# A change to a kernel

A Trainium2 kernel in Tile for eight cores. Each change is traced through the code before it is run; then its result is given, and at the end why.

## The inputs

From the reference program:

~~~python
kernel_name = 'mk_prb_d1_jaxref_r8_58dbd1'
~~~

The reference program's inputs, by name, type and shape, before any split over the cores:

~~~text
L0_attn_x: bfloat16 [16, 512, 128]
L0_attn_ln_g: bfloat16 [128]
L0_attn_ln_b: bfloat16 [128]
L0_attn_Wq: bfloat16 [128, 128]
L0_attn_bq: bfloat16 [128]
L0_attn_Wk: bfloat16 [128, 128]
L0_attn_bk: bfloat16 [128]
L0_attn_Wv: bfloat16 [128, 128]
L0_attn_bv: bfloat16 [128]
L0_ffn_router_w: bfloat16 [8, 128]
L0_ffn_expert_bias: bfloat16 [8]
L0_ffn_w1: bfloat16 [8, 256, 128]
L0_ffn_w3: bfloat16 [8, 256, 128]
L0_ffn_w2: bfloat16 [8, 128, 256]
L0_ffn_sw1: bfloat16 [2, 256, 128]
L0_ffn_sw3: bfloat16 [2, 256, 128]
L0_ffn_sw2: bfloat16 [2, 128, 256]
~~~

## The kernel

This version passes the check below. Parts that the changes do not touch are left out, as marked.

~~~python
import ml_dtypes
import numpy as np
from concourse import mybir
import concourse.bass as bass
F32 = mybir.dt.float32
BF = mybir.dt.bfloat16
I32 = mybir.dt.int32
U32 = mybir.dt.uint32
AF = mybir.ActivationFunctionType
ALU = mybir.AluOpType
AX = mybir.AxisListType
EPS = 1e-5
SHIFT = 60.0
SAFE_BOUND = 132.0
NT = 23
def input_shard_spec():
    return {"L0_attn_x": (("core_a", "core_b", "hbm"), None, None)}
def _consts():
    p = np.arange(128)
    ident = np.eye(128)
    blockones = (p[:, None] // 8 == np.arange(16)[None, :]).astype(np.float64)
    sel = np.zeros((128, 64))
# ... lines 23 to 25 left out
    before = (p[:, None] < p[None, :]).astype(np.float64)
    row = np.tile(p[None, :].astype(np.float64), (128, 1))
# ... lines 28 to 37 left out
    iota = np.tile(np.arange(8, dtype=np.float32)[None, :], (128, 1))
    e = np.arange(8)
    before8 = np.tile((e[None, :] < e[:, None]).astype(np.float32).reshape(1, 64), (128, 1))
    iota24 = np.tile(np.arange(24, dtype=np.float32)[None, :], (128, 1))
# ... lines 42 to 45 left out
def kernel(tc, ins, outs):
# ... lines 47 to 52 left out
    xn_d = nc.dram_tensor("xn_dram", [1024, 128], BF)
    y_d = nc.dram_tensor("y_dram", [128 * NT, 128], F32)
    with tc.sbuf_pool(name="sb", bufs=1) as sb, tc.sbuf_pool(name="work", bufs=2) as wk, tc.sbuf_pool(
        name="pp", bufs=15
    ) as pp, tc.sbuf_pool(name="wp", bufs=4) as wpool, tc.sbuf_pool(name="gp", bufs=3) as gp, tc.psum_pool(name="psS", bufs=3) as psS, tc.psum_pool(name="psB", bufs=1) as psB:
        x_sb = sb.tile([128, 2, 4, 128], BF, name="x_sb")
        for b in range(2):
            nc.sync.dma_start(out=x_sb[:, b], in_=x[b].rearrange("(p j) d -> p j d", p=128))
        bfc = sb.tile([128, 976], BF, name="bfc")
        nc.scalar.dma_start(out=bfc[:, 0:208], in_=bfc_d[:, 0:208])
        fc = sb.tile([128, 237], F32, name="fc")
        ident, blk, sel = bfc[:, 0:128], bfc[:, 128:144], bfc[:, 144:208]
        before, row128 = bfc[:, 208:336], bfc[:, 336:464]
# ... lines 66 to 69 left out
        w1s = sb.tile([128, 4, 128], BF, name="w1s")
        w3s = sb.tile([128, 4, 128], BF, name="w3s")
        w2s = sb.tile([128, 2, 2, 128], BF, name="w2s")
        wcat = sb.tile([128, 3, 16, 128], BF, name="wcat")
        xg = sb.tile([128, 24, 128], BF, name="xg")
        w2r = xg[:, 0:16].rearrange("p (a e) d -> p a e d", a=2)
        wts = {}
        xrT = sb.tile([128, 2, 512], BF, name="xrT")
        wqkv = sb.tile([128, 3, 128], BF, name="wqkv")
        def tload(dst, src):
            nc.sync.dma_start(out=dst, in_=src, transpose=True)
        tload(w1s[:].rearrange("p t h -> p (t h)"), ins["L0_ffn_sw1"].rearrange("e h d -> (e h) d"))
        for i, n in enumerate(("L0_attn_Wq", "L0_attn_Wk", "L0_attn_Wv")):
            nc.sync.dma_start(out=wqkv[:, i], in_=ins[n][:, :])
        tload(xrT[:].rearrange("p b t -> p (b t)"), x.rearrange("b t d -> (b t) d"))
        nc.sync.dma_start(out=fc[:], in_=fc_d[:, :])
        nc.sync.dma_start(out=bfc[:, 208:464], in_=bfc_d[:, 208:464])
        def late_loads():
            tload(wcat[:, 0].rearrange("p t h -> p (t h)"), ins["L0_ffn_w1"].rearrange("e h d -> (e h) d"))
            tload(wcat[:, 1].rearrange("p t h -> p (t h)"), ins["L0_ffn_w3"].rearrange("e h d -> (e h) d"))
            tload(w2r.rearrange("p a e d -> p a (e d)"), ins["L0_ffn_w2"].rearrange("e d h -> (e d) h"))
            for a in range(2):
                nc.sync.dma_start(out=wcat[:, 2].rearrange("p (e a) d -> p a e d", a=2)[:, a], in_=w2r[:, a])
            nc.sync.dma_start(out=bfc[:, 464:976], in_=bfc_d[:, 464:976])
        def small_loads():
            tload(w3s[:].rearrange("p t h -> p (t h)"), ins["L0_ffn_sw3"].rearrange("e h d -> (e h) d"))
            tload(w2s[:].rearrange("p a e d -> p a (e d)"), ins["L0_ffn_sw2"].rearrange("e d h -> (e d) h"))
        vecs = sb.tile([128, 3], BF, name="vecs")
        for i, n in enumerate(("L0_attn_ln_g", "L0_attn_ln_b", "L0_attn_bq")):
            nc.gpsimd.dma_start(out=vecs[:, i : i + 1], in_=ins[n][:].rearrange("(p o) -> p o", o=1))
        bv = sb.tile([128, 128], BF, name="bv")
        nc.gpsimd.dma_start(
            out=bv[:], in_=ins["L0_attn_bv"][:].rearrange("(o p) -> o p", o=1).to_broadcast([128, 128])
        )
        rw_n = sb.tile([8, 128], BF, name="rw_n")
        nc.gpsimd.dma_start(out=rw_n[:], in_=ins["L0_ffn_router_w"][:, :])
        eb = sb.tile([128, 8], BF, name="eb")
        nc.gpsimd.dma_start(
            out=eb[:], in_=ins["L0_ffn_expert_bias"][:].rearrange("(o p) -> o p", o=1).to_broadcast([128, 8])
        )
        epsc = sb.tile([128, 1], F32, name="epsc")
        nc.vector.memset(epsc[:, 0:1], EPS)
        onesb = sb.tile([128, 128], BF, name="onesb")
        nc.vector.memset(onesb[:], 1.0)
        kg = sb.tile([128, 4, 2, 512], BF, name="kg")
        vp = sb.tile([128, 2, 4, 16, 32], BF, name="vp")
        def clear_v(b, eng):
            eng.memset(vp[:, b].rearrange("p k h c -> p (k h c)").bitcast(F32), 0.0)
            eng.memset(vp[:, b, :, :, 8:9], 1.0)
        clear_v(0, nc.vector)
        warm = sb.tile([128, 2], F32, name="warm")
        nc.scalar.activation(warm[:, 0:1], epsc[:, 0:1], AF.Sqrt)
        bc = lambda ap, sh: ap.to_broadcast(sh)
        mv = sb.tile([128, 2, 4, 2], F32, name="mv")
        rs = sb.tile([128, 2, 2, 4], F32, name="rs")
        xn = sb.tile([128, 2, 4, 128], BF, name="xn")
        xb = sb.tile([128, 2, 4, 128], BF, name="xb")
        xnT = sb.tile([128, 2, 512], BF, name="xnT")
        xaT = sb.tile([128, 2, 512], BF, name="xaT")
        sts = sb.tile([128, 2, 4, 6], F32, name="sts")
        def stat(b, j):
            nc.vector.bn_stats(sts[:, b, j], x_sb[:, b, j])
        def aggr(b, j):
            nc.vector.bn_aggr(mv[:, b, j], sts[:, b, j])
        ve = sb.tile([128, 2, 2, 4], F32, name="ve")
        mhalf = sb.tile([128, 8], F32, name="mhalf")
        nc.vector.memset(mhalf[:], -0.5)
        def var_eps(b, kind):
            if kind:
                nc.vector.tensor_scalar(ve[:, b, 1], mv[:, b, :, 1], 1.0 + EPS, EPS * EPS, ALU.mult, ALU.add)
            else:
                nc.vector.tensor_scalar(ve[:, b, 0], mv[:, b, :, 1], EPS, None, ALU.add)
        def rstd_pow(out_, in_):
            nc.gpsimd.tensor_tensor(out_, in_, mhalf[:, 0 : in_.shape[1]], ALU.pow)
        nmr = sb.tile([128, 2, 4], F32, name="nmr")
        def norm_rows(b, kind, js=range(4)):
            dst = (xn, xb)[kind]
            for j in js:
                rstd = rs[:, b, kind, j : j + 1]
                if b == 0:
                    nc.vector.tensor_scalar(
                        dst[:, b, j], x_sb[:, b, j], mv[:, b, j, 0:1], rstd, ALU.subtract, ALU.mult
                    )
                else:
                    nc.gpsimd.tensor_scalar(
                        dst[:, b, j], x_sb[:, b, j], rstd, nmr[:, kind, j : j + 1], ALU.mult, ALU.add
                    )
        tps = {}
        def norm_t(b, kind, tag):
            tp = tps[b, kind] = bank(tag, BF, "tp")
            for j in range(4):
                nc.tensor.transpose(tp[:, j * 128 : j * 128 + 128], (xn, xb)[kind][:, b, j], ident)
        def norm_evac(b, kind):
            if kind == 0:
                if b == 0:
                    nc.scalar.activation(xnT[:, b], tps[b, 0][:], AF.Copy)
                else:
                    nc.vector.tensor_copy(xnT[:, b], tps[b, 0][:])
            else:
                nc.vector.tensor_scalar(xaT[:, b], tps[b, 1][:], vecs[:, 0:1], vecs[:, 1:2], ALU.mult, ALU.add)
        def bank(tag, dtype=F32, name="bk"):
            return (psS if tag == "S" else psB).tile([128, 512], dtype, name=name, tag=tag)
        scr = sb.tile([128, 2048], BF, name="scr")
        ggs = sb.tile([128, 2, 4, 512], BF, name="ggs")
        def gate(dst, hp, w):
            th = scr[:].bitcast(F32).rearrange("p (a t) -> p a t", a=2)
            nc.scalar.activation(th[:, :, 0:w], hp[:, :, 0:w], AF.Tanh, scale=0.5)
            nc.vector.scalar_tensor_tensor(dst, th[:, :, 0:w], 1.0, hp[:, :, 0:w], ALU.add, ALU.mult)
        def shared_h1(b, pair):
            hp = psS.tile([128, 2, 512], F32, name="hp", tag="S")
            u = 2 * pair
            for i in range(2):
                nc.tensor.matmul(hp[:, i], lhsT=w1s[:, u + i], rhs=xnT[:, b], start=True, stop=True)
            if b == 0:
                nc.scalar.activation(ggs[:, b, u : u + 2], hp[:], AF.Silu)
            else:
                gate(ggs[:, b, u : u + 2], hp, 512)
        def shared_h3(b, u, tag):
            h3 = bank(tag, name="h3")
            nc.tensor.matmul(h3[:], lhsT=w3s[:, u], rhs=xnT[:, b], start=True, stop=True)
            nc.vector.tensor_tensor(ggs[:, b, u], h3[:], ggs[:, b, u], ALU.mult)
        base = sb.tile([128, 2, 4, 128], F32, name="base")
        def shared_w2(b, tag, qts=range(4)):
            fp = bank(tag, name="fp")
            for qt in qts:
                for u in range(4):
                    nc.tensor.matmul(
                        fp[:, qt * 128 : qt * 128 + 128],
                        lhsT=ggs[:, b, u, qt * 128 : qt * 128 + 128],
                        rhs=w2s[:, u % 2, u // 2],
                        start=(u == 0),
                        stop=(u == 3),
                    )
            bv_ = base[:, b].rearrange("p q d -> p (q d)")
            xv = x_sb[:, b].rearrange("p q d -> p (q d)")
            if b == 0:
                nc.vector.tensor_tensor(bv_, fp[:], xv, ALU.add)
            else:
                nc.vector.scalar_tensor_tensor(bv_, fp[:], 0.5, xv, ALU.mult, ALU.add)
        idx = sb.tile([128, 24], U32, name="idx")
        s_u = sb.tile([128, 2, 8], U32, name="s_u")
        wch = sb.tile([128, 2, 8], F32, name="wch")
        ek = sb.tile([1, 24], I32, name="ek")
        xgT, ggr = {}, {}
        gg1 = sb.tile([128, 2, 512], BF, name="gg1")
        ysb = sb.tile([128, 512], F32, name="ysb")
        yg = wcat[:, 0:2].rearrange("p m u d -> p (m u d)").bitcast(F32).rearrange("p (t c d) -> p t c d", t=8, c=2)
        def tiles(g):
            return range(4 * g, min(4 * g + 4, NT))
        def dispatch(g):
            for k in tiles(g):
                nc.gpsimd.indirect_dma_start(
                    out=xg[:, k],
                    out_offset=None,
                    in_=xn_d[:, :],
                    in_offset=bass.IndirectOffsetOnAxis(ap=idx[:, k : k + 1], axis=0),
                )
        def fetch(g):
            wts[g] = wpool.tile([128, 4, 3, 2, 128], BF, name="wt")
            for i, k in enumerate(tiles(g)):
                v = nc.values_load(
                    ek[0:1, k : k + 1],
                    engines=[mybir.EngineType.SP],
                    min_val=0,
                    max_val=14,
                    skip_runtime_bounds_check_because="clamped to 7 and doubled when computed",
                )
                nc.sync.dma_start(out=wts[g][:, i], in_=wcat[:, :, bass.ds(v, 2)])
        def turn(g):
            n = len(tiles(g))
            xgT[g] = gp.tile([128, 4, 128], BF, name="xgT")
            nc.sync.dma_start(
                out=xgT[g][:, 0:n], in_=xg[:, 4 * g : 4 * g + n].rearrange("p a d -> p (a d)"), transpose=True
            )
        def routed_h1(g):
            hp = psS.tile([128, 2, 512], F32, name="hp", tag="S")
            w = 128 * len(tiles(g))
            for h in range(2):
                for i, k in enumerate(tiles(g)):
                    nc.tensor.matmul(
                        hp[:, h, 128 * i : 128 * i + 128],
                        lhsT=wts[g][:, i, 0, h],
                        rhs=xgT[g][:, i],
                        start=True,
                        stop=True,
                    )
            ggr[g] = gg1
            gate(ggr[g][:, :, 0:w], hp, w)
        def routed_h3(g, h, tag):
            h3 = bank(tag, name="h3")
            w = 128 * len(tiles(g))
            for i, k in enumerate(tiles(g)):
                nc.tensor.matmul(
                    h3[:, 128 * i : 128 * i + 128], lhsT=wts[g][:, i, 1, h], rhs=xgT[g][:, i], start=True, stop=True
                )
            nc.vector.tensor_tensor(ggr[g][:, h, 0:w], h3[:, 0:w], ggr[g][:, h, 0:w], ALU.mult)
        def routed_w2(g, tag):
            yp = bank(tag, name="y")
            n = len(tiles(g))
            for i, k in enumerate(tiles(g)):
                for h in range(2):
                    nc.tensor.matmul(
                        yp[:, 128 * i : 128 * i + 128],
                        lhsT=ggr[g][:, h, 128 * i : 128 * i + 128],
                        rhs=wts[g][:, i, 2, h],
                        start=(h == 0),
                        stop=(h == 1),
                    )
            nc.vector.tensor_copy(ysb[:, 0 : 128 * n], yp[:, 0 : 128 * n])
            nc.sync.dma_start(
                out=y_d[512 * g : 512 * g + 128 * n, :].rearrange("(a p) d -> p a d", p=128),
                in_=ysb[:, 0 : 128 * n].rearrange("p (a d) -> p a d", d=128),
            )
        def collect(t):
            for c in range(2):
                nc.gpsimd.indirect_dma_start(
                    out=yg[:, t, c],
                    out_offset=None,
                    in_=y_d[:, :],
                    in_offset=bass.IndirectOffsetOnAxis(ap=s_u[:, c, t : t + 1], axis=0),
                )
        def combine(t):
            for c in range(2):
                bt = base[:, t // 4, t % 4]
                nc.vector.scalar_tensor_tensor(bt, yg[:, t, c], wch[:, c, t : t + 1], bt, ALU.mult, ALU.add)
        qT = sb.tile([128, 2, 512], BF, name="qT")
        qx = sb.tile([128, 3, 2, 512], BF, name="qx")
        kT = sb.tile([128, 2, 512], BF, name="kT")
        kc = sb.tile([128, 2, 512], BF, name="kc")
        nkb = sb.tile([128, 2], F32, name="nkb")
        def QG(g, b, cols, r):
            return qT[r, b, cols] if g == 0 else qx[r, g - 1, b, cols]
        ps = {}
        bqs = sb.tile([128, 1], F32, name="bqs")
        def q_part(b, tag):
            pq = bank(tag, name="pq")
            nc.tensor.matmul(pq[:], lhsT=wqkv[:, 0], rhs=xaT[:, b], start=True, stop=True)
            ps["q", b] = pq
        def q_evac(b):
            if b == 0:
                nc.scalar.activation(qT[:, b], ps["q", b][:], AF.Identity, bias=bqs[:], scale=8.0**-0.5)
            else:
                nc.vector.tensor_scalar(qT[:, b], ps["q", b][:], vecs[:, 2:3], 8.0**-0.5, ALU.add, ALU.mult)
        def q_copies(b):
            nc.sync.dma_start(out=qx[:, :, b], in_=qT[:, b].unsqueeze(1).to_broadcast([128, 3, 512]))
        def k_part(b, tag):
            pk = bank(tag, name="pk")
            nc.tensor.matmul(pk[:], lhsT=wqkv[:, 1], rhs=xaT[:, b], start=True, stop=True)
            ps["k", b] = pk
        def k_evac(b):
            nc.vector.tensor_scalar(
                kT[:, b], ps["k", b][:], 1.0, 0.0, ALU.mult, ALU.add, accum_out=nkb[:, b : b + 1]
            )
            nc.vector.tensor_scalar(nkb[:, b : b + 1], nkb[:, b : b + 1], -1.0 / 512, None, ALU.mult)
        def k_centre(b):
            eng = nc.vector if b else nc.gpsimd
            eng.tensor_scalar(kc[:, b], kT[:, b], 1.0, nkb[:, b : b + 1], ALU.mult, ALU.add)
        def k_mask(b, gs):
            for g in gs:
                if b or g == 0:
                    nc.vector.tensor_scalar(
                        kg[:, g, b], kT[:, b], nkb[:, b : b + 1], kmask[:, g : g + 1], ALU.add, ALU.mult
                    )
                else:
                    nc.gpsimd.tensor_scalar(kg[:, g, b], kc[:, b], kmask[:, g : g + 1], 0.0, ALU.mult, ALU.add)
        def v_part(b, tag):
            pv = psB.tile([128, 4, 128], F32, name="pv", tag=tag)
            for kt in range(4):
                nc.tensor.matmul(
                    pv[:, kt], lhsT=xaT[:, b, kt * 128 : kt * 128 + 128], rhs=wqkv[:, 2], start=True, stop=True
                )
            ps["v", b] = pv
        def v_evac(b):
            nc.vector.tensor_tensor(
                vp[:, b, :, :, 0:8],
                ps["v", b][:].rearrange("p k (h d) -> p k h d", d=8),
                bc(bv[:].rearrange("p (h d) -> p h d", d=8).unsqueeze(1), [128, 4, 16, 8]),
                ALU.add,
            )
        rt = {}
        def router_a(tag):
            rp = bank(tag, BF, "rp")
            nc.tensor.transpose(rp[:, 0:8], rw_n[:], ident[0:8, 0:8])
            rt["rwT"] = sb.tile([128, 8], BF, name="rwT")
            nc.vector.tensor_copy(rt["rwT"][:], rp[:, 0:8])
        def router_mm(tag):
            rwT = rt["rwT"]
            lp = rt["lp"] = psB.tile([128, 9, 8], F32, name="lp", tag=tag)
            for t in range(8):
                lhs = xrT[:, t // 4].rearrange("d (p j) -> d j p", j=4)[:, t % 4]
                nc.tensor.matmul(lp[:, t], lhsT=lhs, rhs=rwT[:], start=True, stop=True)
            nc.tensor.matmul(lp[:, 8], lhsT=onesb[:], rhs=rwT[:], start=True, stop=True)
        def router_steps():
            lp = rt["lp"]
            S = [128, 8, 8]
            ls = sb.tile([128, 9, 8], F32, name="ls")
            nc.vector.tensor_copy(ls[:], lp[:])
            yield
            lg = sb.tile(S, F32, name="lg")
            t1 = sb.tile(S, F32, name="t1")
# ... lines 370 to 383 left out
            mx = sb.tile(S, F32, name="mx")
            ix = sb.tile(S, U32, name="ix")
# ... lines 386 to 388 left out
            df = rt["df"] = sb.tile([128, 8], F32, name="df")
# ... lines 390 to 393 left out
            oh = sb.tile([128, 2, 8, 8], F32, name="oh")
# ... lines 395 to 397 left out
            m = sb.tile([128, 64], BF, name="m")
            flat = lambda ap: ap.rearrange("p t e -> p (t e)")
            nc.vector.tensor_tensor(m[:], flat(oh[:, 0]), flat(oh[:, 1]), ALU.add)
            yield
            rk = bank(rt["tag"], name="rk")
            nc.tensor.matmul(rk[:, 64:72], lhsT=onesb[:], rhs=m[:, 0:8], start=True, stop=False, skip_group_check=True)
            for t in range(1, 8):
# ... lines 405 to 414 left out
            nq = sb.tile([128, 8], F32, name="nq")
            nc.vector.tensor_scalar(nq[:], rk[:, 64:72], 1.0 / 128, None, ALU.mult)
            yield
            c88 = sb.tile(S, F32, name="c88")
            nc.vector.tensor_tensor(c88[:], bc(iota8.unsqueeze(1), S), bc(nq[:].unsqueeze(2), S), ALU.is_lt)
            te = sb.tile([128, 8], F32, name="te")
# ... lines 421 to 424 left out
            tb = sb.tile([128, 8], F32, name="tb")
            nc.vector.tensor_reduce(tb[:], c88[:], op=ALU.add, axis=AX.X)
            yield
            sl = sb.tile(S, F32, name="sl")
# ... lines 429 to 436 left out
            sf = sb.tile([128, 16], F32, name="sf")
# ... lines 438 to 441 left out
            au = sb.tile([128, 16], U32, name="au")
            nc.vector.tensor_scalar(au[:], su, 7, None, ALU.logical_shift_right)
            af = sb.tile([128, 16], F32, name="af")
            nc.vector.tensor_copy(af[:], au[:])
            bf = sb.tile([128, 16], F32, name="bf")
            nc.vector.scalar_tensor_tensor(bf[:], af[:], -128.0, sf[:], ALU.mult, ALU.add)
            yield
            oa = sb.tile([128, 2, 8, 24], BF, name="oa")
            A = [128, 16, 24]
            oa3 = oa[:].rearrange("p c t a -> p (c t) a")
            nc.vector.tensor_tensor(oa3, bc(iota24.unsqueeze(1), A), bc(af[:].unsqueeze(2), A), ALU.is_equal)
            pa = sb.tile([128, 16, 2, 24], BF, name="pa")
# ... lines 454 to 458 left out
            yield
            ob = scr[:].rearrange("p (i b) -> p i b", b=128)
            for i in range(16):
                eng = nc.vector if i < 11 else nc.gpsimd
                eng.tensor_scalar(ob[:, i], row128, bf[:, i : i + 1], None, ALU.is_equal)
            yield
            ik = bank(rt["tag"], name="ik")
            for i in range(16):
                nc.tensor.matmul(
# ... lines 468 to 473 left out
            ee = sb.tile([1, 8], F32, name="ee")
            nc.vector.tensor_tensor(ee[:], tb[0:1], te[0:1], ALU.add)
            ce = sb.tile([1, 24, 8], F32, name="ce")
            E8 = [1, 24, 8]
            nc.vector.tensor_tensor(ce[:], bc(ee[:].unsqueeze(1), E8), bc(iota24[0:1].unsqueeze(2), E8), ALU.is_le)
            ef = sb.tile([1, 24], F32, name="ef")
            nc.vector.tensor_reduce(ef[:], ce[:], op=ALU.add, axis=AX.X)
            nc.vector.tensor_scalar(ek[:], ef[:], 7.0, 2.0, ALU.min, ALU.mult)
            ih = sb.tile([128, 24], F32, name="ih")
            nc.vector.tensor_scalar(ih[:], ik[:, 24:48], 128.0, None, ALU.mult)
            nc.vector.tensor_tensor(idx[:], ih[:], ik[:, 0:24], ALU.add)
            yield
        def router_th():
            th = rt["th"] = sb.tile([128, 8], F32, name="th")
            nc.scalar.activation(th[:], rt["df"][:], AF.Tanh, scale=0.5)
        def router_weights():
            th = rt["th"]
            nc.vector.tensor_scalar(wch[:, 0], th[:], 0.25, 0.25, ALU.mult, ALU.add)
            nc.vector.tensor_scalar(wch[:, 1], th[:], -0.25, 0.25, ALU.mult, ALU.add)
        yall = sb.tile([128, 2, 4, 4, 4, 8], F32, name="yall")
        flag = sb.tile([1, 2], I32, name="flag")
        sq = scr[:, 0:1024].rearrange("p (i t) -> p i t", i=2)
        bd = {}
        def squares(b):
            eng = nc.vector if b else nc.gpsimd
            eng.tensor_tensor(sq[:, 0], qT[:, b], qT[:, b], ALU.mult)
            eng.tensor_tensor(sq[:, 1], kc[:, b], kc[:, b], ALU.mult)
        def bound_mm(tag):
            np_ = bank(tag, name="np")[:, 0:128].rearrange("p (t i h) -> p t i h", t=4, i=2)
            for t in range(4):
                for i in range(2):
                    nc.tensor.matmul(
                        np_[:, t, i], lhsT=sq[:, i, t * 128 : t * 128 + 128], rhs=blk, start=True, stop=True
                    )
            bd["np"] = np_
        def bound_a():
            bd["nm"] = wk.tile([128, 32], F32, name="nm")
            nc.vector.tensor_reduce(bd["nm"][:], bd["np"].rearrange("p t i h -> p (i h) t"), op=ALU.max, axis=AX.X)
        def bound_b(tag):
            tp = bank(tag, name="nmT")[0:32, 0:128]
            nc.tensor.transpose(tp, bd["nm"][:], identf)
            bd["cm"] = wk.tile([32, 1], F32, name="cm32")
            nc.vector.tensor_reduce(bd["cm"][:], tp, op=ALU.max, axis=AX.X)
        def bound_c(tag, b):
            rp = bank(tag, name="rowp")[0:1, 0:32]
            nc.tensor.matmul(rp, lhsT=bd["cm"][:], rhs=identf[0:32, 0:32], start=True, stop=True)
            row = wk.tile([1, 32], F32, name="row")
            nc.vector.tensor_copy(row[:], rp)
            nc.vector.tensor_tensor(row[:, 0:16], row[:, 0:16], row[:, 16:32], ALU.mult)
            bm = wk.tile([1, 1], F32, name="bm")
            nc.vector.tensor_reduce(bm[:], row[:, 0:16], op=ALU.max, axis=AX.X)
            nc.vector.tensor_scalar(flag[:, b : b + 1], bm[:], SAFE_BOUND * SAFE_BOUND, None, ALU.is_le)
        cmx = sb.tile([128, 4, 16], F32, name="cmx")
        cmb = sb.tile([128, 4, 16], BF, name="cmb")
        cmt = sb.tile([16, 4, 128], BF, name="cmt")
        def true_max(b):
            for h in range(16):
                j, g = h // 4, h % 4
                r = slice(32 * j, 32 * j + 32)
                for qp in range(2):
                    s2 = psS.tile([128, 2, 512], F32, name="s2", tag="S")
                    for i in range(2):
                        q0 = (2 * qp + i) * 128
                        nc.tensor.matmul(
                            s2[:, i], lhsT=QG(g, b, slice(q0, q0 + 128), r), rhs=kg[r, g, b], start=True, stop=True
                        )
                    nc.vector.tensor_reduce(cmx[:, 2 * qp : 2 * qp + 2, h], s2[:], op=ALU.max, axis=AX.X)
            nc.vector.tensor_scalar(cmb[:], cmx[:], -1.0, SHIFT, ALU.mult, ALU.add)
            cp = psB.tile([16, 4, 128], BF, name="cmp", tag="m0")
            for qt in range(4):
                nc.tensor.transpose(cp[:, qt], cmb[:, qt], ident)
            nc.vector.tensor_copy(cmt[:], cp[:])
            for g in range(4):
                nc.vector.tensor_scalar(kg[:, g, b], kg[:, g, b], spare[:, g : g + 1], None, ALU.add)
                pl = psB.tile([128, 512], F32, name="pl", tag="m1")
                nc.tensor.matmul(
                    pl[:], lhsT=place[0:16, g], rhs=cmt[:].rearrange("h q t -> h (q t)"), start=True, stop=True
                )
                qd = qT[:, b] if g == 0 else qx[:, g - 1, b]
                nc.vector.scalar_tensor_tensor(qd, qd, kept[:, g : g + 1], pl[:], ALU.mult, ALU.add)
        outt = sb.tile([128, 2, 4, 4, 4, 8], BF, name="outt")
        ptiles, avt = {}, {}
        groups = [(b, qh, g) for b in range(2) for qh in range(2) for g in range(4)]
        def halves(G, kp):
            i = G - 12
            return i // 2, 2 * (i % 2) + kp
        def scores_half(G, kp, split):
            qp, g = halves(G, kp)
            ss = [psS.tile([128, 2, 4, 2, 64], F32, name="s", tag="S") for _ in range(2)]
            for jps in ((1,), (0,)) if split else ((0, 1),):
                for kt in range(4):
# ... lines 565 to 576 left out
                for jp in jps:
                    p = ptiles[G, kp, jp] = pp.tile([128, 2, 4, 128], BF, name="p")
                    nc.scalar.activation(p[:], ss[jp][:].rearrange("k j t q p -> k j t (q p)"), AF.Exp, bias=-SHIFT)
        def scores(G, kp, split=False, redo=False):
            b, qh, g = groups[G]
            if G >= 12:
                scores_half(G, kp, split)
                return
            ss = [psS.tile([128, 2, 2, 256], F32, name="s", tag="S") for _ in range(2)]
            for jps in ((1,), (0,)) if split else ((0, 1),):
                for k2 in range(2):
                    kt = 2 * kp + k2
                    for jp in jps:
                        for j in (2 * jp, 2 * jp + 1):
                            r = slice(32 * j, 32 * j + 32)
                            nc.tensor.matmul(
                                ss[j // 2][:, j % 2, k2],
                                lhsT=kg[r, g, b, kt * 128 : kt * 128 + 128],
                                rhs=QG(g, b, slice(qh * 256, qh * 256 + 256), r),
                                start=True,
                                stop=True,
                            )
                for jp in jps:
                    if not redo:
                        ptiles[G, kp, jp] = pp.tile([128, 2, 2, 256], BF, name="p")
                    nc.scalar.activation(ptiles[G, kp, jp][:], ss[jp][:], AF.Exp, bias=-SHIFT)
        def weighted(G, kp, jps=(0, 1)):
            b, qh, g = groups[G]
            if kp == 0 and 0 in jps:
                avt[G] = psB.tile([128, 512], F32, name="av", tag="m0")
            av = avt[G]
            if G >= 12:
                g = halves(G, kp)[1]
                for kt in range(4):
                    for jp in jps:
                        for i in range(2):
                            j = 2 * jp + i
                            nc.tensor.matmul(
                                av[32 * j : 32 * j + 32, 128 * kp : 128 * kp + 128],
                                lhsT=vp[:, 1, kt, 4 * j + g],
                                rhs=ptiles[G, kp, jp][:, i, kt],
                                start=(kt == 0),
                                stop=(kt == 3),
                                skip_group_check=True,
                            )
                return
            for k2 in range(2):
                kt = 2 * kp + k2
                for jp in jps:
                    for i in range(2):
                        j = 2 * jp + i
                        nc.tensor.matmul(
                            av[32 * j : 32 * j + 32, 0:256],
                            lhsT=vp[:, b, kt, 4 * j + g],
                            rhs=ptiles[G, kp, jp][:, i, k2],
                            start=(kt == 0),
                            stop=(kt == 3),
                            skip_group_check=True,
                        )
        avss = {}
        def av_evac(G, cols=slice(0, 256)):
            avss[G] = wk.tile([128, 256], BF, name="avs")
            nc.vector.tensor_copy(avss[G][:, cols], avt[G][:, cols])
        def finish_half(G, tag, kps=(0, 1)):
            qp, g = halves(G, kps[0])
            n = len(kps)
            r = slice(64 * qp, 64 * qp + 64)
            ypb = psB.tile([128, 512], F32, name="yp", tag=tag)
            yp = ypb[r, 0 : 128 * n].rearrange("p (k q c) -> p k q c", k=n, q=2)
            for i, kp in enumerate(kps):
                for q in range(2):
                    c = 128 * kp + 64 * q
                    nc.tensor.matmul(yp[:, i, q], lhsT=avss[G][:, c : c + 64], rhs=sel, start=True, stop=True)
            normalize(ypb, r, g, n)
        def normalize(ypb, r, g, n, between=None):
            yp = ypb[r, 0 : 128 * n].rearrange("p (k j c) -> p k j c", k=n, c=16)
            rc = wk.tile([128, 2, 8], F32, name="rch")
            nc.vector.reciprocal(rc[r, 0:n], yp[:, :, :, 8])
            if between:
                between()
            nc.vector.tensor_tensor(
                yall[r, 1, 2:4].rearrange("p q j g d -> p g (q j) d")[:, g : g + n],
                yp[:, :, :, 0:8],
                bc(rc[r, 0:n].unsqueeze(3), [r.stop - r.start, n, 8, 8]),
                ALU.mult,
            )
        def weighted_direct(ypb, kp, jp):
            for q in range(2):
                for j in (2 * jp, 2 * jp + 1):
                    c = 64 * q + 16 * j
                    for kt in range(4):
                        nc.tensor.matmul(
                            ypb[64:128, c : c + 16],
                            lhsT=ptiles[15, kp, jp][:, j % 2, kt, 64 * q : 64 * q + 64],
                            rhs=vp[:, 1, kt, 4 * j + 2 + kp, 0:16],
                            start=(kt == 0),
                            stop=(kt == 3),
                        )
        def finish(G, tag="m1"):
            if G >= 12:
                finish_half(G, tag)
                return
            b, qh, g = groups[G]
            avs = avss.pop(G)
            ypb = psB.tile([128, 512], F32, name="yp", tag=tag)
            yp = ypb[:, 0:128].rearrange("p (q j c) -> p q j c", q=2, j=4)
            for q in range(2):
                nc.tensor.matmul(
                    yp[:, q].rearrange("p j c -> p (j c)"),
                    lhsT=avs[:, q * 128 : q * 128 + 128],
                    rhs=sel,
                    start=True,
                    stop=True,
                )
            rc = wk.tile([128, 2, 4], F32, name="rc")
            nc.vector.reciprocal(rc[:], yp[:, :, :, 8])
            qs = slice(2 * qh, 2 * qh + 2)
            nc.vector.tensor_tensor(
                yall[:, b, qs, :, g], yp[:, :, :, 0:8], bc(rc[:].unsqueeze(3), [128, 2, 4, 8]), ALU.mult
            )
        def last_add(qp, g0, g1):
            r = slice(64 * qp, 64 * qp + 64)
            merge = lambda ap: ap[r, 1, 2:4].rearrange("p q j g d -> p (q j) (g d)")[:, :, 8 * g0 : 8 * g1]
            nc.vector.tensor_tensor(
                merge(outt),
                merge(yall),
                base[r, 1, 2:4].rearrange("p q (j e) -> p (q j) e", j=4)[:, :, 8 * g0 : 8 * g1],
                ALU.add,
            )
        every = sb.tile([128, 4, 8, 256], BF, name="every")
        def send(c, r=slice(0, 128)):
            b, qh = c // 2, c % 2
            qs = slice(2 * qh, 2 * qh + 2)
            src = outt[r, b, qs].rearrange("p q j g d -> p (q j g d)")
            if c < 3:
                nc.vector.tensor_tensor(
                    src,
                    yall[:, b, qs].rearrange("p q j g d -> p (q j g d)"),
                    base[:, b, qs].rearrange("p q d -> p (q d)"),
                    ALU.add,
                )
            got = every[r, c]
            name = "s%d_%d" % (c, r.start)
            with tc.collective(replica_groups=[list(range(8))], shared_outs=[got], sems=1, stream=name) as cc:
                (recv,) = cc.sems
                inc = cc.remote_dma_broadcast_einops(got, src, remote_sem=recv, repeat="R p f -> S p R f")
                cc.wait_inc(recv, inc, acquire=[got])
            ov = out.rearrange("(r b) (p h f) d -> b h p r (f d)", b=2, p=128, h=2)[b, qh, r]
            half = ov.shape[0] // 2
            for h in (slice(0, half), slice(half, 2 * half)):
                nc.sync.dma_start(out=ov[h], in_=got[h])
        def send_last():
            rs_ = [slice(64, 88), slice(88, 128)]
            src = [outt[r, 1, 2:4].rearrange("p q j g d -> p (q j g d)") for r in rs_]
            got = [every[r, 3] for r in rs_]
            with tc.collective(replica_groups=[list(range(8))], shared_outs=got, sems=2, stream="last") as cc:
# ... lines 733 to 736 left out
                for g, inc, sem in zip(got, incs, cc.sems):
                    cc.wait_inc(sem, inc, acquire=[g])
            for g, r, queue in zip(got, rs_, (nc.scalar, nc.sync)):
                ov = out.rearrange("(r b) (p h f) d -> b h p r (f d)", b=2, p=128, h=2)[1, 1, r]
                queue.dma_start(out=ov, in_=g)
        E = mybir.EngineType
        A, B = "m0", "m1"
        with tc.manual_schedule(engines={E.PE, E.Activation, E.DVE, E.Pool, E.SP}):
            def keep_warm(n, pool, tag):
                wm = pool.tile([128, 512], F32, name="wm", tag=tag)
                for i in range(n):
                    nc.tensor.matmul(
                        wm[:].rearrange("p (a c) -> p a c", a=4),
                        lhsT=onesb[:],
                        rhs=onesb[:].unsqueeze(1).to_broadcast([128, 4, 128]),
                        start=True,
                        stop=True,
                    )
            keep_warm(10, psS, "S")
            clear_v(1, nc.gpsimd)
            stat(0, 0)
            for j in range(1, 4):
# ... lines 759 to 768 left out
            norm_rows(0, 1)
            norm_t(0, 1, A)
            norm_rows(0, 0)
            norm_t(0, 0, B)
            norm_evac(0, 1)
            norm_evac(0, 0)
            nc.vector.tensor_scalar(bqs[:], vecs[:, 2:3], 8.0**-0.5, None, ALU.mult)
            k_part(0, A)
            q_part(0, "S")
            q_evac(0)
            k_evac(0)
            q_copies(0)
            k_mask(0, (0,))
            small_loads()
            nc.sync.dma_start(out=xn_d[0:512, :].rearrange("(j p) d -> p j d", p=128), in_=xn[:, 0])
            late_loads()
            k_centre(0)
            shared_h1(0, 0)
            shared_h1(0, 1)
            k_mask(0, (1,))
            squares(0)
            stat(1, 1)
            stat(1, 2)
            aggr(1, 0)
            stat(1, 3)
            aggr(1, 1)
            aggr(1, 2)
            aggr(1, 3)
            var_eps(1, 0)
            var_eps(1, 1)
            rstd_pow(merged(rs, 1), merged(ve, 1))
            router_a(B)
            router_mm(B)
            rt["tag"] = B
            scores(0, 0)
            v_part(0, A)
            R = router_steps()
            step = lambda: next(R)
            step()
            step()
            v_evac(0)
            nc.vector.scalar_tensor_tensor(
                nmr[:], rs[:, 1], -1.0, bc(mv[:, 1, :, 0].unsqueeze(1), [128, 2, 4]), ALU.mult, ALU.mult
            )
            step()
            scores(0, 1)
            bound_mm(A)
            step()
            norm_rows(1, 0)
            k_mask(0, (2, 3))
            norm_rows(1, 1)
            bound_a()
            step()
            step()
            bound_b(A)
            step()
            bound_c(A, 0)
            scores(1, 0)
            step()
            step()
            step()
            scores(1, 1)
            step()
            step()
            nc.sync.dma_start(out=xn_d[512:1024, :].rearrange("(j p) d -> p j d", p=128), in_=xn[:, 1])
            router_th()
            def redo_if_unsafe(b, spec):
                v = nc.values_load(flag[0:1, b : b + 1], min_val=0, max_val=1)
                with tc.If(v == 0):
                    true_max(b)
                    for G in spec:
                        for kp in range(2):
                            scores(G, kp, redo=True)
            redo_if_unsafe(0, (0, 1))
            def av(G):
                weighted(G, 0)
                weighted(G, 1)
                av_evac(G)
            h1_at = {5: (0,), 6: (1,), 7: (2,), 8: (3,), 9: (4,), 10: (5,)}
            h3_at = {G + 1: gg for G, gg in h1_at.items()}
            w2_at = h3_at
            late = False
            for G in range(2, 16):
                g = G - 5
                if G == 8:
                    redo_if_unsafe(1, ())
                scores(G, 0)
                if G == 2:
                    step()
                    step()
                    av(0)
                    step()
                elif G == 3:
                    router_weights()
                    dispatch(0)
                    fetch(0)
                    dispatch(1)
                    dispatch(2)
                    dispatch(3)
                    dispatch(4)
                    dispatch(5)
                    turn(0)
                    fetch(1)
                    finish(1)
                    norm_t(1, 1, B)
                    norm_evac(1, 1)
                    k_part(1, B)
                    k_evac(1)
                else:
                    finish(G - 2)
                if G == 4:
                    q_part(1, A)
                    q_evac(1)
                    k_centre(1)
                    squares(1)
                    q_copies(1)
                    turn(1)
                    fetch(2)
                    norm_t(1, 0, B)
                    norm_evac(1, 0)
                if G == 5:
                    shared_h3(0, 0, A)
                    shared_h3(0, 1, B)
                    bound_mm(A)
                    bound_a()
                for gg in h3_at.get(G, ()):
                    routed_h3(gg, 0, A)
                    routed_h3(gg, 1, B)
                if G == 15:
                    for t in (6, 7):
                        combine(t)
                    last_add(0, 0, 4)
                    send(3, slice(0, 64))
                scores(G, 1, split=late)
                late = False
                av(G - 1)
                if G == 2:
                    finish(0)
                    step()
                if G == 3:
                    v_part(1, B)
                    v_evac(1)
                if G == 4:
                    k_mask(1, range(4))
                if G == 5:
                    bound_b(B)
                    bound_c(B, 1)
                    shared_h3(0, 2, A)
                    shared_h3(0, 3, B)
                if G == 6:
                    shared_w2(0, B)
                for gg in w2_at.get(G, ()):
                    routed_w2(gg, A)
                for gg in h1_at.get(G, ()):
                    routed_h1(gg)
                    late = True
                if G in (5, 6, 7):
                    turn(G - 3)
                    fetch(G - 2)
                if G == 8:
                    turn(5)
                if G == 11:
                    for t in range(8):
                        collect(t)
                if G in (11, 12):
                    shared_h1(1, G - 11)
                    late = True
                if G in (12, 13):
                    shared_h3(1, 2 * (G - 12), A)
                    shared_h3(1, 2 * (G - 12) + 1, B)
                if G == 13:
                    shared_w2(1, B)
                if G == 12:
                    combine(0)
                    combine(1)
                    send(0)
                if G == 13:
                    combine(2)
                    combine(3)
                    send(1)
                if G == 14:
                    combine(4)
                    combine(5)
                    send(2)
            last = slice(64, 128)
            yp2 = psB.tile([128, 512], F32, name="yp2", tag=B)
            weighted_direct(yp2, 0, 0)
            weighted_direct(yp2, 0, 1)
            finish_half(14, A)
            yp3 = psS.tile([128, 512], F32, name="yp3", tag="S")
            weighted_direct(yp3, 1, 0)
            weighted_direct(yp3, 1, 1)
            normalize(yp2, last, 2, 1, between=lambda: last_add(1, 0, 2))
# ... lines 962 to 965 left out
~~~

## The check

Each version is built for the chip and then run in the instruction-level simulator with its race detector on. The run must end, and the outputs must be finite and agree with the reference within bounds. A version can fail by a data race, a semaphore race, a deadlock, NaN or inf, wrong values, a read of memory that it has not written, or a refusal by the build. The simulator fills memory that was never written with NaN and refuses most reads of bytes that still belong to an earlier tile. Tile gives a tile its slot at its first write; tiles of one tag take their slots in the order in which the code first writes them, while other ready work may be reordered; a deadlock over slots is found when the kernel is built.

## Change 1, to the kernel above

~~~diff
--- before.py
+++ after.py
@@ -171,10 +171,15 @@
             return (psS if tag == "S" else psB).tile([128, 512], dtype, name=name, tag=tag)
         scr = sb.tile([128, 2048], BF, name="scr")
         ggs = sb.tile([128, 2, 4, 512], BF, name="ggs")
-        def gate(dst, hp, w):
-            th = scr[:].bitcast(F32).rearrange("p (a t) -> p a t", a=2)
+        th = scr[:].bitcast(F32).rearrange("p (a t) -> p a t", a=2)
+        opened = []
+        def open_gate(dst, hp, w):
             nc.scalar.activation(th[:, :, 0:w], hp[:, :, 0:w], AF.Tanh, scale=0.5)
-            nc.vector.scalar_tensor_tensor(dst, th[:, :, 0:w], 1.0, hp[:, :, 0:w], ALU.add, ALU.mult)
+            opened.append((dst, hp, w))
+        def shut_gate():
+            for dst, hp, w in opened:
+                nc.vector.scalar_tensor_tensor(dst, th[:, :, 0:w], 1.0, hp[:, :, 0:w], ALU.add, ALU.mult)
+            opened.clear()
         def shared_h1(b, pair):
             hp = psS.tile([128, 2, 512], F32, name="hp", tag="S")
             u = 2 * pair
@@ -183,7 +188,7 @@
             if b == 0:
                 nc.scalar.activation(ggs[:, b, u : u + 2], hp[:], AF.Silu)
             else:
-                gate(ggs[:, b, u : u + 2], hp, 512)
+                open_gate(ggs[:, b, u : u + 2], hp, 512)
         def shared_h3(b, u, tag):
             h3 = bank(tag, name="h3")
             nc.tensor.matmul(h3[:], lhsT=w3s[:, u], rhs=xnT[:, b], start=True, stop=True)
@@ -254,7 +259,7 @@
                         stop=True,
                     )
             ggr[g] = gg1
-            gate(ggr[g][:, :, 0:w], hp, w)
+            open_gate(ggr[g][:, :, 0:w], hp, w)
         def routed_h3(g, h, tag):
             h3 = bank(tag, name="h3")
             w = 128 * len(tiles(g))
@@ -322,7 +327,7 @@
             )
             nc.vector.tensor_scalar(nkb[:, b : b + 1], nkb[:, b : b + 1], -1.0 / 512, None, ALU.mult)
         def k_centre(b):
-            eng = nc.vector if b else nc.gpsimd
+            eng = nc.vector
             eng.tensor_scalar(kc[:, b], kT[:, b], 1.0, nkb[:, b : b + 1], ALU.mult, ALU.add)
         def k_mask(b, gs):
             for g in gs:
@@ -497,7 +502,7 @@
         def squares(b):
             eng = nc.vector if b else nc.gpsimd
             eng.tensor_tensor(sq[:, 0], qT[:, b], qT[:, b], ALU.mult)
-            eng.tensor_tensor(sq[:, 1], kc[:, b], kc[:, b], ALU.mult)
+            nc.vector.tensor_tensor(sq[:, 1], kc[:, b], kc[:, b], ALU.mult)
         def bound_mm(tag):
             np_ = bank(tag, name="np")[:, 0:128].rearrange("p (t i h) -> p t i h", t=4, i=2)
             for t in range(4):
@@ -539,13 +544,13 @@
                         )
                     nc.vector.tensor_reduce(cmx[:, 2 * qp : 2 * qp + 2, h], s2[:], op=ALU.max, axis=AX.X)
             nc.vector.tensor_scalar(cmb[:], cmx[:], -1.0, SHIFT, ALU.mult, ALU.add)
-            cp = psB.tile([16, 4, 128], BF, name="cmp", tag="m0")
+            cp = psS.tile([16, 4, 128], BF, name="cmp", tag="S")
             for qt in range(4):
                 nc.tensor.transpose(cp[:, qt], cmb[:, qt], ident)
             nc.vector.tensor_copy(cmt[:], cp[:])
             for g in range(4):
                 nc.vector.tensor_scalar(kg[:, g, b], kg[:, g, b], spare[:, g : g + 1], None, ALU.add)
-                pl = psB.tile([128, 512], F32, name="pl", tag="m1")
+                pl = bank("S", name="pl")
                 nc.tensor.matmul(
                     pl[:], lhsT=place[0:16, g], rhs=cmt[:].rearrange("h q t -> h (q t)"), start=True, stop=True
                 )
@@ -785,8 +790,8 @@
             k_centre(0)
             shared_h1(0, 0)
             shared_h1(0, 1)
+            squares(0)
             k_mask(0, (1,))
-            squares(0)
             stat(1, 1)
             stat(1, 2)
             aggr(1, 0)
@@ -797,40 +802,38 @@
             var_eps(1, 0)
             var_eps(1, 1)
             rstd_pow(merged(rs, 1), merged(ve, 1))
+            scores(0, 0)
             router_a(B)
+            bound_mm(A)
+            bound_a()
             router_mm(B)
+            bound_b(A)
             rt["tag"] = B
-            scores(0, 0)
-            v_part(0, A)
             R = router_steps()
             step = lambda: next(R)
             step()
+            bound_c(A, 0)
             step()
-            v_evac(0)
+            scores(0, 1)
             nc.vector.scalar_tensor_tensor(
                 nmr[:], rs[:, 1], -1.0, bc(mv[:, 1, :, 0].unsqueeze(1), [128, 2, 4]), ALU.mult, ALU.mult
             )
             step()
-            scores(0, 1)
-            bound_mm(A)
             step()
             norm_rows(1, 0)
+            nc.sync.dma_start(out=xn_d[512:1024, :].rearrange("(j p) d -> p j d", p=128), in_=xn[:, 1])
             k_mask(0, (2, 3))
             norm_rows(1, 1)
-            bound_a()
+            step()
+            v_part(0, A)
             step()
             step()
-            bound_b(A)
-            step()
-            bound_c(A, 0)
             scores(1, 0)
             step()
+            v_evac(0)
             step()
             step()
             scores(1, 1)
-            step()
-            step()
-            nc.sync.dma_start(out=xn_d[512:1024, :].rearrange("(j p) d -> p j d", p=128), in_=xn[:, 1])
             router_th()
             def redo_if_unsafe(b, spec):
                 v = nc.values_load(flag[0:1, b : b + 1], min_val=0, max_val=1)
@@ -845,104 +848,105 @@
                 weighted(G, 1)
                 av_evac(G)
             h1_at = {5: (0,), 6: (1,), 7: (2,), 8: (3,), 9: (4,), 10: (5,)}
-            h3_at = {G + 1: gg for G, gg in h1_at.items()}
-            w2_at = h3_at
             late = False
             for G in range(2, 16):
-                g = G - 5
-                if G == 8:
-                    redo_if_unsafe(1, ())
+                now = h1_at.get(G - 1, ())
+                before_ = h1_at.get(G - 2, ())
                 scores(G, 0)
                 if G == 2:
                     step()
                     step()
+                    step()
+                    step()
                     av(0)
+                elif G == 3:
                     step()
-                elif G == 3:
-                    router_weights()
+                    finish(0)
                     dispatch(0)
                     fetch(0)
                     dispatch(1)
-                    dispatch(2)
-                    dispatch(3)
-                    dispatch(4)
-                    dispatch(5)
-                    turn(0)
-                    fetch(1)
-                    finish(1)
-                    norm_t(1, 1, B)
-                    norm_evac(1, 1)
-                    k_part(1, B)
-                    k_evac(1)
+                    router_weights()
                 else:
                     finish(G - 2)
-                if G == 4:
-                    q_part(1, A)
-                    q_evac(1)
-                    k_centre(1)
-                    squares(1)
-                    q_copies(1)
-                    turn(1)
-                    fetch(2)
-                    norm_t(1, 0, B)
-                    norm_evac(1, 0)
-                if G == 5:
-                    shared_h3(0, 0, A)
-                    shared_h3(0, 1, B)
-                    bound_mm(A)
-                    bound_a()
-                for gg in h3_at.get(G, ()):
-                    routed_h3(gg, 0, A)
-                    routed_h3(gg, 1, B)
+                for gg in before_:
+                    routed_w2(gg, A)
+                if G == 13:
+                    shared_w2(1, A)
+                if G == 12:
+                    for t in range(8):
+                        collect(t)
+                shut_gate()
                 if G == 15:
                     for t in (6, 7):
                         combine(t)
                     last_add(0, 0, 4)
                     send(3, slice(0, 64))
+                av(G - 1)
                 scores(G, 1, split=late)
                 late = False
-                av(G - 1)
+                for gg in now:
+                    routed_h3(gg, 0, B)
+                    routed_h3(gg, 1, A)
+                for gg in h1_at.get(G, ()):
+                    routed_h1(gg)
+                    late = True
                 if G == 2:
-                    finish(0)
                     step()
                 if G == 3:
-                    v_part(1, B)
-                    v_evac(1)
+                    finish(1)
+                    norm_t(1, 1, B)
+                    norm_evac(1, 1)
+                    k_part(1, A)
+                    k_evac(1)
+                    q_part(1, B)
+                    q_evac(1)
+                    q_copies(1)
+                    turn(0)
+                    fetch(1)
+                    turn(1)
+                    for gg in range(2, 6):
+                        dispatch(gg)
                 if G == 4:
-                    k_mask(1, range(4))
+                    k_centre(1)
+                    squares(1)
+                    shared_h3(0, 0, A)
+                    shared_h3(0, 1, B)
+                    bound_mm(A)
+                    bound_a()
+                    fetch(2)
+                    turn(2)
+                    fetch(3)
+                    k_mask(1, (0, 1))
+                    bound_b(B)
                 if G == 5:
-                    bound_b(B)
                     bound_c(B, 1)
                     shared_h3(0, 2, A)
                     shared_h3(0, 3, B)
+                    k_mask(1, (2, 3))
                 if G == 6:
+                    turn(3)
+                    v_part(1, B)
+                    v_evac(1)
+                if G == 7:
+                    fetch(4)
+                    turn(4)
+                    norm_t(1, 0, B)
+                    norm_evac(1, 0)
+                if G == 8:
+                    fetch(5)
+                    turn(5)
                     shared_w2(0, B)
-                for gg in w2_at.get(G, ()):
-                    routed_w2(gg, A)
-                for gg in h1_at.get(G, ()):
-                    routed_h1(gg)
-                    late = True
-                if G in (5, 6, 7):
-                    turn(G - 3)
-                    fetch(G - 2)
-                if G == 8:
-                    turn(5)
-                if G == 11:
-                    for t in range(8):
-                        collect(t)
+                    redo_if_unsafe(1, (8,))
                 if G in (11, 12):
                     shared_h1(1, G - 11)
                     late = True
                 if G in (12, 13):
-                    shared_h3(1, 2 * (G - 12), A)
-                    shared_h3(1, 2 * (G - 12) + 1, B)
+                    shared_h3(1, 2 * (G - 12), B)
+                    shared_h3(1, 2 * (G - 12) + 1, A)
                 if G == 13:
-                    shared_w2(1, B)
-                if G == 12:
                     combine(0)
                     combine(1)
                     send(0)
-                if G == 13:
                     combine(2)
                     combine(3)
                     send(1)
~~~

### Trace

**Step 1, the hunks in order.**
- `gate` splits into `open_gate` (ScalarE Tanh into `th`, a view of `scr`) and `shut_gate` (VectorE multiply into `dst`, later). `hp` (tag S) and `th` live longer.
- `shared_h1(1, ·)` and `routed_h1` call `open_gate`.
- `k_centre(0)` and the second line of `squares(0)` move from GpSimd to VectorE (`kc`, `sq`).
- In `true_max`, `cp` and `pl` move from m0/m1 to tag S.
- The prologue is reordered: squares, bounds on A, router on B, `v_part(0, A)`, the step calls and the `xn_d` store.
- The loop is reordered: `av` before `scores(G, 1)`; `routed_w2` two trips after `routed_h1`; new places for `turn`, `fetch`, `dispatch`, `norm_t`, `v_part(1)`, `collect`, `shared_w2(1)` and the redo.

**Step 2, can the longer-lived `hp` block tag S?** `psS` has 3 slots of `[128, 2, 512]` F32, that is 2 banks each; with m0 and m1 that makes 8 banks. First trip with a gate, G=5: `scores(5, 1)` takes two slots and `hp` the third. At G=6, `scores(6, 0)` takes the two that the Exps of G=5 release. `shut_gate()` then reads `hp`, before `scores(6, 1)` or the next `hp`. The loads are 2+1, never 4. The last trips, G=11 to 13 with `shared_h1`, have the same shape, and G=12 onward still takes two `s` tiles in `scores_half`. No cycle here.

**Step 3, is `th` or `gg1` overwritten too early?** At each G, `shut_gate` precedes `routed_h1`, so Tanh of the next group writes `th` after the VectorE read in program order, and Tile tracks that dependency. For `gg1`: group 0 opens at G=5, is shut at G=6, multiplied by `routed_h3` at G=6, and read by `routed_w2(0, A)` at G=7; the G=7 `shut_gate()` stands after that read. Group 5 opens at G=10, shuts at 11, and has its `routed_w2` at 12. `scr` also carries `sq` and `ob`: `squares(1)` and `bound_mm(A)` are at G=4, before the first Tanh at G=5, and the router steps finish at G=3. Closed.

**Step 4, step counts.** Before the change: 12 in the prologue, then 2+1+1 at G=2, making 16. After: 10 in the prologue (1, 1, 2, 1, 2, 1, 2), then 4+1 at G=2 and 1 at G=3, making 16. The last one writes `idx` and `ek` before `dispatch(0)` and `fetch(0)`. `router_th` needs `rt["df"]`, which an earlier part of the generator sets; the exact yield is in left-out lines of `router_steps`.

**Step 5, pools of the routed weights.** `wpool` has 4 slots: `fetch(4)` at G=7 reuses group 0's, last read by `routed_w2(0)` earlier at G=7; `fetch(5)` at G=8 follows `routed_w2(1)`. `gp` has 3: `turn(3)` at G=6 follows `routed_h3(0, ·)` at G=6; `turn(4)` and `turn(5)` follow in the same way. `collect` at G=12 follows `routed_w2(5, A)`, whose store to `y_d` comes before it in the code. `avs` has 2 buffers: avs(0) and avs(1) are made at G=2; `finish(0)` at G=3 precedes `av(2)`. All close.

**Step 6, `redo_if_unsafe(1, (8,))` at the end of G=8.** `flag[0:1, 1]` is written by `bound_c(B, 1)` at G=5. The open `hp` of group 3 holds one S slot; `s2`, `cp` and `pl` use the other two, one after another. `scores(8, ·)` is recomputed into the existing `ptiles[8, ...]`, and `av(8)` comes only at G=9. Scores of G=9 and later read the changed `kg`. Closed.

**Step 7, engines.** `kT` and `kc` are SBUF, so VectorE is allowed; `nkb` is an F32 `[128, 1]` scalar. GpSimd keeps only SBUF operands, `sq[:, 0]` from `qT`. Legal.

**Step 8, batch 1's shared expert: who writes `ggs[:, 1, u]` before `shared_w2(1, A)`?** Old order at G=13: `shared_h3(1, 2..3)` and then `shared_w2(1, B)`. The new call stands higher in the body, before `shut_gate()`. By trips:
- G=11, end: `shared_h1(1, 0)` opens; it records `ggs[:, 1, 0:2]` and writes nothing there yet.
- G=12: `shut_gate()` writes `ggs[:, 1, 0:2]`. Near the end, `shared_h1(1, 1)` opens and records `ggs[:, 1, 2:4]`; then `shared_h3(1, 0, B)` and `shared_h3(1, 1, A)` multiply u=0 and u=1.
- G=13: `if G == 13: shared_w2(1, A)` runs first. Its loop `for u in range(4)` uses `lhsT=ggs[:, b, u, qt * 128 : ...]` with u=2 and u=3. Only afterwards does `shut_gate()` write `ggs[:, 1, 2:4]`, and `shared_h3(1, 2, B)` and `(1, 3, A)` come later still.

Does another line write `ggs[:, 1, 2:4]` earlier? `shared_h1(0, ·)` and `shared_h3(0, ·)` write batch 0 only; no memset touches `ggs`. `sb` has `bufs=1` and `ggs` its own slot, so the bytes belong to `ggs` and were never written.

**Step 9, can reordering rescue it?** The calls are inside `tc.manual_schedule` for PE and DVE. Tile derives dependencies from traced order, so the later multiply becomes a write-after-read behind these matmuls, not a producer for them. The read comes first on every schedule.

**Step 10, what it yields.** The tile exists, since batch 0 and u=0, 1 of batch 1 are written; by step 8 the bytes are not an earlier tile's. They hold the simulator's NaN fill. The matmuls for u=2 and u=3 read them as `lhsT`. `combine(4)` at G=14 and `send(2)` use `base[:, 1]` for `outt` and `out`.

**Step 11, remaining places.** The m0 order at G=13 is `shared_w2(1, A)`, `av(12)`, `shared_h3(1, 3, A)`, each evacuated by VectorE before the next. `norm_t(1, 0, B)` at G=7 precedes `shared_h1(1, 0)` at G=11. `v_part(1, B)` at G=6 precedes `av(8)`. `shared_w2(0, B)` at G=8 precedes `combine(0)` at G=13.

**Step 12, weighing.** No slot cycle, illegal operand or unordered access was found in the printed lines. One fault is certain on every schedule: `shared_w2(1, A)` reads `ggs[:, 1, 2:4]` one gate too early. Its cause is a read of unwritten bytes, which hold the simulator's NaN fill, so G is the near alternative; the forecast is NaN on the way to the output.

Verdict before the run: it produces NaN or inf (chance of passing: 3 in 100).

### Result

The version deadlocked.

~~~text
concourse.bass_interp.DeadlockException: Deadlock detected!
Tile s2_1498 (needed by I-1497, BassTileConditionalBlock from kernel.py::840) is waiting for a slot of tag 'S' of pool 'psS' (bufs=3); only 1 of that tag's slots is held (by hp_1440), but this control-flow block can't start until as many are free as its body uses.
If the tiles on a line above must be live at the same time, raise bufs= for their tag or give some of them another tag.
Core 0, ins I-1675, InstMatmult from kernel.py::597 deadlocked waiting for instruction I-1640, InstTensorScalarPtr from kernel.py::558 to complete in instruction I-1675
Core 0, ins I-1675, InstMatmult from kernel.py::597 deadlocked waiting for instruction I-1637, InstTensorScalarPtr from kernel.py::552 to complete in instruction I-1675
Core 0, ins I-1675, InstMatmult from kernel.py::597 deadlocked waiting for instruction I-1497, BassTileConditionalBlock from kernel.py::840 to start in instruction I-1675
Core 0, ins I-1675, InstMatmult from kernel.py::597 deadlocked waiting for instruction I-1665, InstMatmult from kernel.py::597 to start in instruction I-1675
Core 0, ins I-1676, InstMatmult from kernel.py::597 deadlocked waiting for instruction I-1640, InstTensorScalarPtr from kernel.py::558 to complete in instruction I-1676
Core 0, ins I-1676, InstMatmult from kernel.py::597 deadlocked waiting for instruction I-1637, InstTensorScalarPtr from kernel.py::552 to complete in instruction I-1676
Core 0, ins I-1676, InstMatmult from kernel.py::597 deadlocked waiting for instruction I-1675, InstMatmult from kernel.py::597 to start in instruction I-1676
Core 0, ins I-1677, InstMatmult from kernel.py::597 deadlock
~~~

## Trying a fix

Tile `s2_1498`, needed by conditional block I-1497 (line 840), waits for tag S. `hp_1440` holds one of its 3 slots, and the block cannot start until as many are free as its body uses. At G=8, `routed_h1(3)` opens `hp` just before `redo_if_unsafe(1, (8,))`; only the `shut_gate()` of G=9, traced after the block, ends its use. I-1675 waits for I-1497 and its writes I-1637 and I-1640; the printed message is cut. Splitting `gate` while keeping the redo after `routed_h1` set it off. The redo needs a point after `shut_gate()` and `scores(8, 1)` but before `routed_h1(3)`; the start of G=8 still holds group 2's `hp`. Same deferred-gate slip: `shared_w2(1, A)` at G=13 reads `ggs[:, 1, 2:4]` before `shut_gate()` writes it. It belongs at G=14.

~~~diff
--- before.py
+++ after.py
@@ -871,5 +871,5 @@
                 for gg in before_:
                     routed_w2(gg, A)
-                if G == 13:
+                if G == 14:
                     shared_w2(1, A)
                 if G == 12:
@@ -884,4 +884,6 @@
                 av(G - 1)
                 scores(G, 1, split=late)
+                if G == 8:
+                    redo_if_unsafe(1, (8,))
                 late = False
                 for gg in now:
@@ -937,5 +939,4 @@
                     turn(5)
                     shared_w2(0, B)
-                    redo_if_unsafe(1, (8,))
                 if G in (11, 12):
                     shared_h1(1, G - 11)
~~~

At the new point no `hp` is open, and both score halves of G=8 end in Exps that release every S slot, so the block can start. `ptiles[8, ...]` exist and `av(8)` comes at G=9. `shared_w2(1, A)` at G=14 follows both `shared_h3` calls of G=13 and precedes `combine(4)`; m0 is evacuated before it. The remaining risk is a fault that the build deadlock hid, such as a race or an ordering in left-out lines. Chance of passing: 82 in 100.

The patched version passed the check.

The run confirms that the patched order builds and passes with both moves made. It tests neither move alone, does not show the read of step 10, and was not run on a chip. The patch cures the fault: the redo still recomputes G=8's scores, and the deferred gate, the S-tag tiles and the new order otherwise stay. The message does not say which group `hp_1440` belongs to, but the code leaves only group 3's: no gate is open at `redo_if_unsafe(0, (0, 1))`, batch 0's `hp` tiles end with their Silu, and groups 0 to 2 are shut before the redo of batch 1. The section on the fix is wrong that change 1 kept the redo in its place: it moved the redo from the start of G=8 to a point after `routed_h1(3)`. With the gate split, the old place would also have had an `hp` open, group 2's.

## Why change 1 failed

The deciding rule comes from the message: a conditional block waits until as many slots of a tag are free as its body uses. The body draws 32 `s2` tiles through `true_max` (16 heads, 2 `qp` each). The message reports one of the three slots held and the other two as too few, so the body counts for all three. Before the change, `gate` issued both reads of `hp` at once, so no gate was open at the redo. For the second fault, a deferred write must be traced ahead of its reader, since dependencies follow traced order.

On a chip. The build stops while the instructions are being ordered, so no program exists and nothing reaches a chip.

The trace in hindsight. Step 6 is wrong: "the other two, one after another" treats the conditional as straight code whose tiles rotate through whatever is free. It recorded the open `hp` but did not test whether a block scheduled as a unit may start with one slot held, nor that the release lies behind the block on DVE. The 32 `s2` tiles, `bufs=3` and the order of `routed_h1(gg)` and the redo in G=8 were printed.

Step 2 counted slots only for scores and gates and left the block out, so its "No cycle here" and the same claim in step 12 are false. The forecast of NaN in step 12 and in the verdict missed as well, because the build stopped on the slots before any value was computed.

Step 8's finding stands on the code. The patched version has `if G == 14:`, after the writes of `ggs[:, 1, 2:4]`, so it lacks that fault. The read of step 10 was not run, because the build stopped first. Step 4's count of 16 before and after is right.

To carry over. When a change keeps a tile open past its old point of release, or moves a `tc.If`, look for a `tc.If` between the tile's first write and its last use. Compare the slots of its tag that are left free with the number of slots that the block's body uses: where, as here, none of the body's tiles of that tag holds a slot yet, the block starts only when that many are free.
